# A change to a kernel

A Trainium2 kernel in Tile. Each change is traced through the code before it is run; then its result is given, and at the end why.

## The reference

~~~python
import numpy as np
import jax
import jax.numpy as jnp
def _softmax(x, axis=-1):
    return jax.nn.softmax(x, axis=axis)
def _gelu(x):
    return jax.nn.gelu(x, approximate=True)
def _silu(x):
    return jax.nn.silu(x)
def _sigmoid(x):
    return jax.nn.sigmoid(x)
def _layernorm(x, axis=-1, eps=1e-05):
    m = jnp.mean(x, axis=axis, keepdims=True)
    v = jnp.var(x, axis=axis, keepdims=True)
    return (x - m) / jnp.sqrt(v + eps)
def _scatter_add(tgt, idx, src, axis=0):
    return tgt.at[idx].add(src)
def _segment_sum(src, seg, n):
    return jax.ops.segment_sum(src, seg, n)
kernel_name = 'mk_gnn_resnorm_d1_gnn_r8_82d4e1'
def setup_inputs(seed: int=0):
    np.random.seed(seed)
    _w = jnp.asarray
    def _rec_inputs():
        import jax
        import jax.numpy as jnp
        _gk = jax.random.key(seed)
        x = -0.000202 + 1 * jax.random.normal(jax.random.fold_in(_gk, 1), (12500, 128), jnp.float32)
        src = jax.random.randint(jax.random.fold_in(_gk, 2), (200000,), 0, 12500, jnp.int32)
        dst = jax.random.randint(jax.random.fold_in(_gk, 3), (200000,), 0, 12500, jnp.int32)
        _o = jnp.argsort(dst, stable=True)
        src = src[_o]
        dst = dst[_o]
        edge_attr_42 = 0.000171677 + 1.0001 * jax.random.normal(jax.random.fold_in(_gk, 11), (200000, 42), jnp.float32)
        edge_weight = jax.random.uniform(jax.random.fold_in(_gk, 13), (200000,), jnp.float32, 0.0, 0.999998)
        node_vec = jax.random.uniform(jax.random.fold_in(_gk, 14), (12500,), jnp.float32, 0.0, 0.999994)
        return (x, src, dst, edge_attr_42, edge_weight, node_vec)
    x, src, dst, edge_attr_42, edge_weight, node_vec = _rec_inputs()
    def _L0_gnn_setup():
        import jax, jax.numpy as jnp
        import numpy as np
        NODE_EMB_DIM = 16
        NUM_REL = 10
        def _rgcn_layer(x, src, dst, edge_type, w_rel, root, bias):
            N = x.shape[0]
            seg = dst * NUM_REL + edge_type
            xs = x[src]
            sums = jax.ops.segment_sum(xs, seg, num_segments=N * NUM_REL)
            cnt = jax.ops.segment_sum(jnp.ones(seg.shape, x.dtype), seg, num_segments=N * NUM_REL)
            mean = (sums / jnp.maximum(cnt, 1.0)[:, None]).reshape(N, NUM_REL, -1)
            return jnp.einsum('nrd,rdo->no', mean, w_rel) + x @ root + bias
        key = jax.random.key(seed)
        ks = jax.random.split(key, 10)
        N, E, C = (6250, 100000, 128)
        s = 1.0 / np.sqrt(C).astype(np.float32)
        x = jax.random.normal(ks[0], (N, C), jnp.float32)
        last_update = jax.random.uniform(ks[1], (N,), jnp.float32)
        t = jax.random.uniform(ks[2], (E,), jnp.float32)
        msg = jax.random.normal(ks[3], (E, 2 * NODE_EMB_DIM + NUM_REL), jnp.float32)
        w_rel1 = jax.random.normal(ks[4], (NUM_REL, C, C), jnp.float32) * s
        root1 = jax.random.normal(ks[5], (C, C), jnp.float32) * s
        b1 = jnp.zeros((C,), jnp.float32)
        w_rel2 = jax.random.normal(ks[6], (NUM_REL, C, C), jnp.float32) * s
        root2 = jax.random.normal(ks[7], (C, C), jnp.float32) * s
        b2 = jnp.zeros((C,), jnp.float32)
        edge_index = jax.random.randint(ks[8], (2, E), 0, N, dtype=jnp.int32)
        return dict(x=x, last_update=last_update, t=t, msg=msg, w_rel1=w_rel1, root1=root1, b1=b1, w_rel2=w_rel2, root2=root2, b2=b2, edge_index=edge_index)
    _L0_gnn_all = _L0_gnn_setup()
    _L0_gnn_in = {k: v for k, v in _L0_gnn_all.items() if k in ('w_rel1', 'root1', 'b1', 'w_rel2', 'root2', 'b2')}
    del _L0_gnn_all
    return {'x': x, 'src': src, 'dst': dst, 'edge_attr_42': edge_attr_42, 'edge_weight': edge_weight, 'node_vec': node_vec, 'L0_gnn_w_rel1': _L0_gnn_in['w_rel1'], 'L0_gnn_root1': _L0_gnn_in['root1'], 'L0_gnn_b1': _L0_gnn_in['b1'], 'L0_gnn_w_rel2': _L0_gnn_in['w_rel2'], 'L0_gnn_root2': _L0_gnn_in['root2'], 'L0_gnn_b2': _L0_gnn_in['b2']}
def reference(x, src, dst, edge_attr_42, edge_weight, node_vec, L0_gnn_w_rel1, L0_gnn_root1, L0_gnn_b1, L0_gnn_w_rel2, L0_gnn_root2, L0_gnn_b2):
    import jax
    import jax.numpy as jnp
    def _L0_gnn_ref(x, last_update, t, msg, w_rel1, root1, b1, w_rel2, root2, b2, edge_index):
        import jax, jax.numpy as jnp
        import numpy as np
        NODE_EMB_DIM = 16
        NUM_REL = 10
        def _rgcn_layer(x, src, dst, edge_type, w_rel, root, bias):
            N = x.shape[0]
            seg = dst * NUM_REL + edge_type
            xs = x[src]
            sums = jax.ops.segment_sum(xs, seg, num_segments=N * NUM_REL)
            cnt = jax.ops.segment_sum(jnp.ones(seg.shape, x.dtype), seg, num_segments=N * NUM_REL)
            mean = (sums / jnp.maximum(cnt, 1.0)[:, None]).reshape(N, NUM_REL, -1)
            return jnp.einsum('nrd,rdo->no', mean, w_rel) + x @ root + bias
        src, dst = (edge_index[0], edge_index[1])
        edge_type = jnp.argmax(msg[:, NODE_EMB_DIM:-NODE_EMB_DIM], axis=1).astype(jnp.int32)
        h = jax.nn.relu(_rgcn_layer(x, src, dst, edge_type, w_rel1, root1, b1))
        return _rgcn_layer(h, src, dst, edge_type, w_rel2, root2, b2)
    edge_index = jnp.stack([src, dst])
    x = _layernorm(x + _L0_gnn_ref(x, node_vec, edge_weight, edge_attr_42, L0_gnn_w_rel1, L0_gnn_root1, L0_gnn_b1, L0_gnn_w_rel2, L0_gnn_root2, L0_gnn_b2, edge_index), axis=-1)
    return x
_drawn_inputs = setup_inputs
def setup_inputs(seed=0):
    import zlib
    import numpy as np
    out = dict(_drawn_inputs(seed))
    spreads = {'L0_gnn_b1': (0.0, 0.1), 'L0_gnn_b2': (0.0, 0.386)}
    factors = {}
    for name, (base, spread) in spreads.items():
        noise = np.random.default_rng([zlib.crc32(name.encode()), seed]).standard_normal(out[name].shape)
        drawn = base * np.exp(spread * noise) if base else spread * noise
        out[name] = jnp.asarray(drawn.astype(out[name].dtype))
    for name, factor in factors.items():
        out[name] = (out[name] * factor).astype(out[name].dtype)
    return out
~~~

## The kernel

This version passes the check below. Parts that the changes do not touch are left out, as marked.

~~~python
from contextlib import ExitStack
import concourse.bass as bass
import concourse.tile as tile
from concourse import bass_isa, mybir
from concourse.bass import ds
from concourse.masks import make_identity
from concourse._compat import with_exitstack
F32 = mybir.dt.float32
BF16 = mybir.dt.bfloat16
I32 = mybir.dt.int32
AF = mybir.ActivationFunctionType
ALU = mybir.AluOpType
AX = mybir.AxisListType
PSUM = bass.MemoryType.PSUM
DRAM = bass.MemoryType.DRAM
DVE = mybir.EngineType.DVE
SP = mybir.EngineType.SP
P = 128
NREL = 10
EMB = 16
RS = 32
WN = 12
KW = NREL * WN
# ... lines 24 to 26 left out
QB = 4
# ... lines 28 to 37 left out
CT = 128
YB = 512
RN = 2 * YB
RT = 11
REACH = 560
SIGMAS = 4.25
BN = 2 * P
KSEEN = (3, 43)
KGAP = 44
# ... lines 47 to 54 stand in the diff
TOPN = (1 << 14) - 1
OFF = 80
EDGE = 2 * OFF + WN
RW = RN + EDGE
W = 128
# ... lines 60 to 63 left out
def rgcn_resnorm_kernel(ctx: ExitStack, tc: tile.TileContext, x, src, dst, attr, w_rel1, root1, b1,
                        w_rel2, root2, b2, out):
    nc = tc.nc
    N, C = x.shape
# ... lines 68 to 75 left out
    NPAD = N + W
    starts = list(range(0, N - YB - 2 * P, BN))
    starts += [*range(starts[-1] + BN, N - P, P), N - P]
    lap = N // RN * RN
    assert lap in starts
    NBLK = len(starts)
    ranges = [[(a, b - a) for a, b in zip(starts, starts[1:] + [N])]]
    def done_after(k):
        if k == NBLK - 1:
# ... lines 85 to 99 left out
    K0, K1 = KSEEN
# ... lines 101 to 103 left out
    NX = T0 + RT
    ER = RT * P
# ... lines 106 to 114 left out
        to, at = [], base
# ... lines 116 to 167 left out
    while u < NT2:
        n, w = group_at(u, UX if u < UX else NT2)
        groups2.append((u, n, w))
        u += n
    width_of = {u + j: w for u, n, w in groups2 for j in range(n)}
    const = ctx.enter_context(tc.tile_pool(name="const", bufs=1))
    dram = ctx.enter_context(tc.tile_pool(name="dram", bufs=1, space=DRAM))
    fin = ctx.enter_context(tc.tile_pool(name="fin", bufs=1))
    small = ctx.enter_context(tc.tile_pool(name="small", bufs=2))
    ps_f = ctx.enter_context(tc.tile_pool(name="ps_f", bufs=2, space=PSUM))
    hD = dram.tile([N, C], F32, name="hD")
    hT = dram.tile([C, N], F32, name="hT")
    XH = dram.tile([2 * N, 2 * C], F32, name="XH")
    YD = dram.tile([(N + 1) * NREL, C], F32, name="YD")
    by_node = YD.rearrange("(n r) c -> n (r c)", r=NREL)
    SD = dram.tile([C, NREL, N], F32, name="SD")
# ... lines 184 to 187 left out
    keep = fast.enter_context(tc.tile_pool(name="keep", bufs=1))
    rows_ = fast.enter_context(tc.tile_pool(name="rows", bufs=2))
    lasting = fast.enter_context(tc.tile_pool(name="lasting", bufs=1))
    gathers = [lasting.tile([P, GQ * C], F32, name=f"g{i}") for i in range(GB)]
    hots_ = [lasting.tile([P, YB], F32, name=f"oh{i}") for i in range(OB)]
    staged = [lasting.tile([P, HB * C], F32, name=f"ys{i}") for i in range(2)]
    turn_of_ = {"g": 0, "oh": 0, "ys": 0}
    def next_of(kind, of):
        turn_of_[kind] += 1
        return of[(turn_of_[kind] - 1) % len(of)]
    first_layer = ExitStack()
    ps_z = first_layer.enter_context(tc.tile_pool(name="ps_z", bufs=1, space=PSUM))
# ... lines 200 to 207 stand in the diff
    wE = keep.tile([P, NT], F32, name="wE")
    moved = keep.tile([P, 2 * G], I32, name="moved")
    movedf = keep.tile([P, 2 * G], F32, name="movedf")
    cc = keep.tile([P, 2, NREL, RW], F32, name="cc")
    def chunk_rows(c):
# ... lines 213 to 232 left out
    def turned(t, c, shift=0):
        t0 = max(0, c * CT - shift)
        p = c * CT + chunk_rows(c) - t0
        p = min(p, CT - shift if c == 0 else CT) if c < NCH - 1 else p
        pt = ps_f.tile([P, YB], F32, name="pf")
        nc.tensor.transpose(pt[:, :p], t[:p], ident[:p, :p])
        return pt, t0, p
# ... lines 240 to 276 left out
    at = [0]
# ... lines 278 to 286 left out
    eps = const.tile([P, 1], F32, name="eps")
# ... lines 288 to 320 left out
        early(0, nc.vector.tensor_scalar(lows, lows, float(P), None, op0=ALU.mult))
# ... lines 322 to 346 left out
    def row_limits():
        tiles = keep.tile([P, RT], F32, name="tiles")
# ... lines 349 to 362 left out
        nc.vector.tensor_tensor(tiles, tiles, tiles, op=ALU.mult)
# ... lines 364 to 377 left out
        nc.vector.scalar_tensor_tensor(m, idx, float(NREL), m, op0=ALU.mult, op1=ALU.add)
# ... lines 379 to 387 left out
    def tile_limits():
# ... lines 389 to 394 left out
        for to, first in zip(reach_of, (low_of, high_of)):
            nc.vector.memset(to, 0.0)
            for i, t in enumerate(first):
# ... lines 398 to 408 left out
        nc.vector.tensor_scalar(b, b, float(STEP * RT), float(STEP * (T0 + RT) + OFF + WN), op0=ALU.mult, op1=ALU.add)
        nc.vector.tensor_scalar(b, b, float(N - 1), -1.0, op0=ALU.min, op1=ALU.mult)
        nc.vector.tensor_scalar(b, b, float(TOPN), None, op0=ALU.add)
        yield 1
# ... lines 413 to 419 stand in the diff
            later(nc.sync.dma_start(t, ro))
            rsb.append(t)
            t = const.tile([P, 1], F32, name=f"b{l}")
            later(nc.sync.dma_start(t, bi.rearrange("(c o) -> c o", o=1)))
            bsb.append(t)
# ... lines 425 to 459 left out
    def types_out(c, got):
# ... lines 461 to 463 left out
        d_i, ty, _ = got
# ... lines 465 to 518 left out
            pc = ps_f.tile([P, 4, P], F32, name="pf")
# ... lines 520 to 541 left out
    def prepared(c):
# ... lines 543 to 559 left out
        at = keys_turned(c, got, d_f)
# ... lines 561 to 573 left out
        held = [pc]
        del pc
        at = weights_turned(c, held)
        yield LAND
        weights_out(c, at)
    def block(k):
        n0, n = ranges[-1][k]
        return n0, n, [(t, min(P, n - t * P)) for t in range(-(-n // P))]
    def rows_dma(sb, dr, k, store):
        n0, n, _ = block(k)
        full = n // P
        pairs = []
        if full:
            pairs.append((sb[:, :full], dr[n0:n0 + full * P, :].rearrange("(t p) c -> p t c", p=P)))
        if n % P:
            pairs.append((sb[:n % P, full], dr[n0 + full * P:n0 + n, :]))
        for a, b in pairs:
            nc.sync.dma_start(b, a) if store else nc.sync.dma_start(a, b)
    zero = const.tile([P, YB], F32, name="zero")
    home = [prep]
    hbs = {}
    def rows_in(k):
        if home[0] is prep:
            if k == NBLK - 1:
                xb = fin.tile([P, 1, C], F32, name="xbe")
            else:
                hbs[k] = prep.tile([P, 2, 2 * C], F32, name=f"hb{k % 2}")
                xb = hbs[k][:, :, :C]
        else:
            xb = home[0].tile([P, 3, C], F32, name="xb")
        rows_dma(xb, x, k, False)
        return xb
    def features_in(k, l, xb):
        n0, n, subs = block(k)
        last = "e" if k == len(ranges[-1]) - 1 else ""
        fT = fin.tile([P, (len(subs) if last else 3) * P], F32, name="fT" + last)
# ... lines 610 to 612 left out
        pt = ps_f.tile([P, YB], F32, name="pf")
# ... lines 614 to 617 left out
    def summed(fT, k, l):
        n0, n, subs = block(k)
        po = ps_f.tile([P, YB], F32, name="pf")
# ... lines 621 to 629 left out
    def block_rows(a, k, l):
        n0, n, subs = block(k)
        pr = ps_f.tile([P, 4, C], F32, name="pf")
# ... lines 633 to 641 left out
    def spans(k):
        n = block(k)[1]
        return [(p, slice(a, b)) for p, a, b in ((P, 0, n // P), (n % P, n // P, -(-n // P))) if p and b > a]
    def normed(k, xb, pr, held=None):
        v = held[0] if held else home[0].tile([P, 3, C], F32, name="v")
        mv = small.tile([P, 4, 2], F32, name="mv")
        rstd = small.tile([P, 4], F32, name="rstd")
        _, n, subs = block(k)
        for p, s in spans(k):
            nc.vector.tensor_tensor(v[:p, s], pr[:p, s], xb[:p, s], op=ALU.add)
        for t, h in subs:
            st = small.tile([P, nc.vector.BN_STATS_DIM], F32, name="st")
            nc.vector.bn_stats(st[:h], v[:h, t, :])
            nc.vector.bn_aggr(mv[:h, t, :], st[:h])
        for p, s in spans(k):
            nc.scalar.activation(rstd[:p, s], mv[:p, s, 1], AF.Sqrt, bias=eps[:p])
            nc.vector.reciprocal(rstd[:p, s], rstd[:p, s])
        o = held[1] if held else home[0].tile([P, 3, C], F32, name="o")
        for t, h in subs:
            nc.vector.tensor_scalar(o[:h, t, :], v[:h, t, :], mv[:h, t, 0:1], rstd[:h, t:t + 1],
                                    op0=ALU.subtract, op1=ALU.mult)
        rows_dma(o, out, k, True)
    HELD = "clamped to a node on the chip"
    def cleared(l, k, h):
        n0, n, _ = block(k)
        o = n0 % RN
        H = NREL // 2
        nc.scalar.activation(cc[:, l, h * H:(h + 1) * H, o:o + n], zero[:, None, :n].to_broadcast([P, H, n]), AF.Copy)
    def sums_stored(k):
        n0, n, _ = block(k)
        o = n0 % RN
        nc.sync.dma_start(SD[:, :, n0:n0 + n], cc[:, 1, :, o:o + n])
# ... lines 674 to 682 left out
    def projected(k, l, sums, w=None, f=None, po=None):
        n = block(k)[1]
        if po is None:
            po = ps_f.tile([P, YB], F32, name="pf")
# ... lines 687 to 700 left out
    def offsets(row, t0, n, limits, ring=True):
# ... lines 702 to 706 left out
        vals = nc.values_load_multi_w_load_instructions(
            row, engines=[DVE], min_val=min(a for a, _ in lims), max_val=max(b for _, b in lims),
# ... lines 709 to 720 left out
    class Later:
        def __init__(self):
            self.due = []
        def at(self, t, f):
            self.due.append((t, f))
        def run(self, t):
            while True:
                now = [d for d in self.due if d[0] <= t]
                if not now:
                    return
                for d in now:
                    self.due.remove(d)
                    d[1](t)
        def job(self, t, g, unit):
            def step(t):
                wait = next(g, None)
                if wait is not None:
                    self.at(t + wait * unit, step)
            self.at(t, step)
    ALL, ONE, TWO = slice(0, 2), slice(0, 1), slice(1, 2)
    END = 1 << 30
    def table_rows(a):
        n = min(2 * YB, N - a)
        h = n // P * P
        nc.scalar.dma_start(XH[a:a + n, :C], x[a:a + n, :])
        if h:
            nc.scalar.dma_start(XH[a:a + h, C:].rearrange("(t p) c -> p t c", p=P),
                                zero[:, None, :C].to_broadcast([P, h // P, C]))
        if n - h:
            nc.scalar.dma_start(XH[a + h:a + n, C:], zero[:n - h, :C])
    def layer_1():
        todo = Later()
        done = 0
        zps, ohs, xbs, fTs = {}, {}, {}, {}
        offs, row = None, None
        def finish(k, t):
            if k < NBLK - 2:
                todo.run(END)
            if k not in fTs:
                xbs[k] = rows_in(k)
                fTs[k] = features_in(k, 0, xbs[k])
            u = QB if t < NT else 0
            v = u // 2
            o = block(k)[0] % RN
            po = [projected(k, 0, cc[:, 0, :, o:o + block(k)[1]], rsb[0], fTs[k])]
            both = has_sums(k)
# ... lines 767 to 775 stand in the diff
                yb = yb_ if u else next_of("zp", fixed)
                nc.tensor.matmul(yb[:h, :m], fin_a[k][:, b * P:b * P + h], wsb[1][:, r:r + m // C, :], start=True, stop=True)
                unkept.append(lambda: projected_kept(yb, b, h, r))
            def projected_kept(yb, b, h, r):
                ys = next_of("ys", staged)
                m = min(HB, NREL - r) * C
                nc.scalar.activation(ys[:h, :m], yb[:h, :m], AF.Copy)
                n0 = block(k)[0] + 1 + b * P
                nc.sync.dma_start(by_node[n0:n0 + h, r * C:r * C + m], ys[:h, :m])
                if (b, r) == groups[-1][::2]:
                    fin_a.pop(k)
            def rows_out(_):
                a = fin_a[k]
                pr = ps_f.tile([P, 4, C], F32, name="pf")
                n0, n, subs = block(k)
                for i, h in subs:
                    nc.tensor.transpose(pr[:h, i, :], a[:, i * P:i * P + h], ident)
                po.append(pr)
            def rows_kept(_):
                pr = po.pop()
                hb = hbs.pop(k)
                for p, s in spans(k):
                    nc.scalar.activation(hb[:p, s, C:], pr[:p, s], AF.Copy)
                rows_dma(hb, XH[N:], k, True)
            def features_kept(_):
                n0, n, _ = block(k)
                nc.sync.dma_start(hT[:, n0:n0 + n], fin_a[k][:, :n])
            groups = [(b, h, r) for b, h in block(k)[2] for r in range(0, NREL, HB)]
            if k <= K1:
                todo.at(t + v, rows_out)
                todo.at(t + 2 * v, rows_kept)
# ... lines 807 to 809 left out
            for j, (b, h, r) in enumerate(groups):
                i = 2 + j if k <= K1 else 1 + j
                todo.at(t + i * u, lambda _, b=b, h=h, r=r: projected_rows(b, h, r))
            todo.at(t + (i + 1) * u, kept_rows)
            if reused:
                todo.at(t + 2 * u, lambda t: cleared(0, k, 0))
                todo.at(t + 3 * u, lambda t: cleared(0, k, 1))
            if both:
                todo.at(t + u, lambda _: sums_stored(k))
            if k == NBLK - 1:
                todo.run(t)
                todo.run(END)
            if both and reused:
                w = 5
                todo.at(t + w * u, lambda t: cleared(1, k, 0))
                todo.at(t + (w + 1) * u, lambda t: cleared(1, k, 1))
            if k + 1 < NBLK - 1:
                def fetch(t):
                    xbs[k + 1] = rows_in(k + 1)
                def turn(t):
                    n0, n, subs = block(k + 1)
                    pt = ps_f.tile([P, YB], F32, name="pf")
                    for i, h in subs:
                        nc.tensor.transpose(pt[:, i * P:i * P + h], xbs[k + 1][:h, i, :], ident[:h, :h])
                    po.append(pt)
                def turned_kept(t):
                    n0, n, subs = block(k + 1)
                    pt = po.pop()
                    fTs[k + 1] = fin.tile([P, 3 * P], F32, name="fT")
                    nc.scalar.activation(fTs[k + 1][:, :n], pt[:, :n], AF.Copy)
                todo.at(t + u, fetch)
# ... lines 841 to 895 stand in the diff
                unkept.pop()()
        fin_a = {}
        yb_ = ps_z.tile([P, YB], F32, name="yb")
        xbs[0] = rows_in(0)
        fTs[0] = features_in(0, 0, xbs[0])
        jobs = Later()
        for c in range(1, NCH):
            jobs.job(max(0, (c - 1) * CP - 3) * QB, prepared(c), QB)
        jobs.job(80 * QB, tile_limits(), 2 * QB)
        jobs.job(180 * QB, row_limits(), 2 * QB)
        for n, a in enumerate(range(0, N, 2 * YB)):
            jobs.at((1 + n * 5 // 2) * QB, lambda t, a=a: table_rows(a))
        jobs.at(0, lambda t: nc.scalar.dma_start(YD[:NREL], zero[:NREL, :C]))
        cuts = sorted({NX, NT, *(t for t in seen_from.values() if t > NX)})
        for a, b in zip(cuts, cuts[1:]):
            for m in range(a, b, G):
                jobs.at(max(0, a // QB - 14) * QB, lambda t, m=m, e=min(b, m + G): shifted_rows(m, e, limit_of(m)))
        jobs.at(90 * QB, lambda t: by_relation(T0, NX, limit_of(T0)))
        for n, a in enumerate(range(0, T0, 2 * G)):
            jobs.at((92 + 2 * n) * QB, lambda t, a=a: by_relation(a, min(T0, a + 2 * G)))
        for i, a in enumerate(range(0, NREL * RW, YB)):
            def wipe(t, a=a):
                m = min(YB, NREL * RW - a)
                nc.scalar.activation(cc[:, 1].rearrange("p r n -> p (r n)")[:, a:a + m], zero[:, :m], AF.Copy)
            jobs.at((2 + i) * QB, wipe)
        used = {}
        turn_of_["zp"] = 0
        fixed = [ps_z.tile([P, YB], F32, name=f"zp{i}") for i in range(4)]
        for p in range(-AHEAD, NPT + BEHIND):
# ... lines 925 to 930 left out
            if p < NPT:
                t0, n = parts[p]
                plain = t0 + n <= NX
                if not plain or p % 2 == 0:
                    g = next_of("g", gathers if plain else gathers[:NEAR])
                if not plain:
                    turn = used[id(g)] = 1 - used.get(id(g), 1)
# ... lines 938 to 949 left out
            def products(g, oh, slot, a, b):
                n = parts[p][1]
                for j in range(a, min(b, n)):
# ... lines 953 to 955 left out
                    zp, o = zps[p, j // 2], j % 2 * 2 * KW
# ... lines 957 to 959 left out
            def sums(a, b, then=None):
# ... lines 961 to 965 left out
                if not a and t0 % CT == 0:
                    row = rows_.tile([1, CT], I32, name="row")
# ... lines 968 to 1030 left out
    comp = fast.enter_context(tc.tile_pool(name="comp", bufs=1))
    home[0] = comp
    ps_y = fast.enter_context(tc.tile_pool(name="ps_y", bufs=1, space=PSUM))
    banks = [ps_y.tile([P, YB], F32, name=f"zy{i}") for i in range(3)]
# ... lines 1035 to 1045 left out
    FIRST = 2 * NREL * RW - N - W
    acc2 = every[:, FIRST:]
    packed = comp.tile([P, -(-NT2 // P), 2 * P], F32, name="packed")
    edge = STEP * (T0 + RT * SPLIT)
    def brought_together(ready, first):
        EW = P + ER
        spans_ = {}
        at = 0
# ... lines 1054 to 1056 left out
        A, X, Y, K, S, V = (spans_[n] for n in "AXYKSV")
# ... lines 1058 to 1060 left out
        turn = flat[:, at + ER // 2:at + ER].bitcast(BF16)
# ... lines 1062 to 1077 left out
        for r, _ in sections[1:]:
# ... lines 1079 to 1090 left out
            pt = ps_f.tile([P, YB], F32, name="pf")
# ... lines 1092 to 1099 left out
        before = mask[:NR, :ER].bitcast(F32)
# ... lines 1101 to 1117 left out
        po = ps_f.tile([P, YB], F32, name="pf")
        nc.tensor.matmul(po[:NR, :3], tri[:NR, :NR], f[:NR, :3], start=True, stop=True)
        nc.vector.scalar_tensor_tensor(before, before, float(LOW), K, op0=ALU.mult, op1=ALU.add)
# ... lines 1121 to 1170 left out
        both = bass.AP(A.tensor, A.offset, [A.ap[0], [far, 2], [1, EW]])
# ... lines 1172 to 1183 left out
            pp = ps_f.tile([P, YB], F32, name="pf")
# ... lines 1185 to 1194 left out
        for _ in head:
# ... lines 1196 to 1216 left out
        ps = ps_f.tile([P, YB], F32, name="pf")
# ... lines 1218 to 1234 left out
        for u, n, _ in groups2:
# ... lines 1236 to 1254 left out
        pk = ps_f.tile([P, YB], F32, name="pf")
# ... lines 1256 to 1270 left out
        pw = ps_f.tile([P, YB], F32, name="pf")
# ... lines 1272 to 1275 left out
    def flagged():
        pf = ps_f.tile([P, YB], F32, name="pf")
# ... lines 1278 to 1281 left out
    def layer_2():
# ... lines 1283 to 1285 left out
        def taken_in_turns(mean):
            rest = [list(walk) for walk in walks]
            order = []
            while sum(u[2] for u in order) < LEAD:
                order.append(rest[0].pop(0))
            end = []
            while sum(u[2] for u in end) < LAST:
                end.insert(0, rest[0].pop())
            owed = 0.0
            while rest[0] or rest[1]:
# ... lines 1296 to 1298 left out
                u = rest[l].pop(0)
                order.append(u)
                owed = min(owed + u[2] * (mean - 3 * u[3] / u[2] - 125), mean)
            return order + end
        mean = 125
        while not (order := taken_in_turns(mean)):
            mean += 1
        bunches = [(False, t, min(QB, b - t), WN) for a, b in ((T0, NX), (0, T0)) for t in range(a, b, QB)]
        plain = len(bunches)
        bunches += order
        NB = len(bunches)
        issued = [0]
        for _, _, n, _ in bunches:
            issued.append(issued[-1] + n)
        NG = issued[-1]
        def reach(b):
            second, t0, n, w = b
# ... lines 1316 to 1321 stand in the diff
        NB2 = len(cuts)
        touching = [[p for p, (lo, hi) in enumerate(reaches) if lo < a + n and hi > a] for a, n in ranges[-1]]
        done_at = [1 + max(t) for t in touching]
        first_at = [min(t) for t in touching]
        AH, BE = 3, 2
        todo, jobs, between = Later(), Later(), Later()
        finals = sorted(range(NB2), key=lambda k: (done_at[k], k))
        heavy = [k for k in finals if block(k)[0] + block(k)[1] > first_sum]
        opening = issued[plain - AH]
        due_at = [issued[max(0, first_at[k] - AH - 2)] for k in range(NB2)]
        for j, k in enumerate(heavy):
            due_at[k] = min(due_at[k], opening + 12 * j - 12)
        begin = sorted(range(NB2), key=lambda k: (due_at[k], k))
        xs = [comp.tile([P, 2, C], F32, name=f"x{i}") for i in range(3)]
        vs = [every[:, FIRST - 4 * BN:FIRST - 3 * BN].rearrange("p (t c) -> p t c", c=C)]
        os_ = [comp.tile([P, 2, C], F32, name=f"o{i}") for i in range(2)]
        hs = [every[:, FIRST - (i + 1) * BN:FIRST - i * BN] for i in range(3)]
        held = [every[:, i * NREL * BN:(i + 1) * NREL * BN].rearrange("p (r n) -> p r n", r=NREL) for i in range(2)]
        turn_of_.update(x=0, v=0, o=0, h=0, sd=0)
        xbs, fTs, sds = {}, {}, {}
        whole, alone = set(), []
        def features_in_turn(j):
            if j < NB2:
                k = begin[j]
                n0, n, _ = block(k)
                fTs[k] = next_of("h", hs)
                nc.sync.dma_start(fTs[k][:, :n], hT[:, n0:n0 + n])
        def begun(j):
            k = begin[j]
            n0, n, _ = block(k)
            po = ps_f.tile([P, YB], F32, name="pf")
            nc.tensor.matmul(po[:, :n], rsb[1], fTs.pop(k)[:, :n], start=True, stop=True)
            nc.scalar.activation(acc2[:, n0:n0 + n], po[:, :n], AF.Identity, bias=bsb[1])
# ... lines 1355 to 1361 stand in the diff
                k = heavy[j]
                n0, n, _ = block(k)
                sds[k] = next_of("sd", held)
                nc.sync.dma_start(sds[k][:, :, :n], SD[:, :, n0:n0 + n])
# ... lines 1366 to 1372 stand in the diff
                    sds.pop(k)
                    seen_in(j + 2)
            def added(_):
                assert k in begin[:begins]
                nc.vector.tensor_tensor(acc2[:, n0:n0 + n], acc2[:, n0:n0 + n], po[:, :n], op=ALU.add)
# ... lines 1378 to 1393 stand in the diff
        for j in range(3):
            features_in_turn(j)
        for j in range(3):
            rows_in_turn(j)
        nc.vector.memset(acc2[:, N:], 0.0)
# ... lines 1399 to 1403 left out
        gs, ohs, zps, offs = {}, {}, {}, {}
        used_ = {}
        ready = set()
        wanted = list(dict.fromkeys(c for second, t0, n, _ in bunches if second for c in (t0 // P, (t0 + n - 1) // P)))
        jobs.job(0, brought_together(ready, wanted), QB)
        made = i = ended = begins = 0
        opened = None
        for p in range(-AH, NB + BE):
            if p == plain - AH:
# ... lines 1413 to 1421 stand in the diff
                second, t0, n, w = bunches[p + AH]
                keys, weights = (keyB, wB) if second else (keyE, wE)
                assert not second or {t0 // P, (t0 + n - 1) // P} <= ready
                ohs[p + AH] = hots(keys[:, t0:t0 + n], weights[:, t0:t0 + n], columns, n, w)
            if p == -AH:
                jobs.run(0)
            while begins < NB2 and due_at[begin[begins]] <= i:
                begun(begins)
                begins += 1
            if p < 0:
                continue
# ... lines 1433 to 1439 stand in the diff
                        turn = used_[id(g)] = 1 - used_.get(id(g), 1)
                    at = GQ - 1 - made % GQ if turn else made % GQ
                    made += 1
                    t = t0 + j
                    if second:
                        gathered(g, at, YD[:, :], idxB[:, t:t + 1], 1)
                    else:
                        gathered(g, at, YD[:NREL * (limit_of(t) + 1), :] if t >= T0 else YD[:, :], idxE[:, t:t + 1], 1)
# ... lines 1448 to 1454 stand in the diff
                i = issued[p + 1]
            if flag is None and i >= NG - 28 * QB:
                assert not jobs.due
                flagged()
                flag = i
            elif flag is not None and not flag_value and i >= flag + 20 * QB:
                flag_value.append(flag_loaded())
            jobs.run(i)
            if opened is None and wanted[0] in ready:
# ... lines 1464 to 1471 stand in the diff
                        if second:
                            m = min(GB2, (UX if t < UX else NT2) - t)
                            assert {t // P, (t + m - 1) // P} <= ready
                            vals = offsets(rowB[:, t:t + m], t, m, bounds2, False)
                        else:
                            m = min(GB2, (NX if t >= T0 else T0) - t)
                            vals = offsets(rowP[:, t:t + m], t, m, bounds, False)
# ... lines 1479 to 1490 stand in the diff
    flag = layer_2()
    in_order.close()
    fast.close()
    gp = ctx.enter_context(tc.tile_pool(name="gp", bufs=2))
# ... lines 1495 to 1498 left out
    def window(b0, k):
        return nc.s_assert_within(b0 + k * W, 0, N - 1, skip_runtime_bounds_check_because=(
# ... lines 1501 to 1581 left out
    def g_messages(l):
        def messages(st):
            _, v, g, ty = st
# ... lines 1585 to 1608 left out
    with tc.If(flag > 0):
# ... lines 1610 to 1612 left out
        for l, table in enumerate((x, hD)):
            nc.vector.memset(acc, 0.0)
            each_tile(g_before(table), [(g_look, g_messages(l)), (g_add, None)])
            for k in range(NBLK):
                xb = rows_in(k)
                pr = block_rows(summed(features_in(k, l, xb), k, l), k, l)
# ... lines 1619 to 1622 left out
def kernel(**inputs):
# ... lines 1624 to 1630 left out
    for name in _INS:
        a = _np.ascontiguousarray(inputs[name])
        arrays[f"in_{name}_dram"] = a
        args.append(nc.dram_tensor(f"in_{name}_dram", a.shape, _mybir.dt.from_np(a.dtype), kind="ExternalInput").ap())
    shape = _np.shape(inputs["x"])
    args.append(nc.dram_tensor("out_0_dram", shape, _mybir.dt.float32, kind="ExternalOutput").ap())
# ... lines 1637 to 1640 left out
~~~

## The check

Each version is built for the chip and then run in the instruction-level simulator with its race detector on. The run must end, and the outputs must be finite and agree with the reference within bounds. A version can fail by a data race, a semaphore race, a deadlock, NaN or inf, wrong values, a read of memory that it has not written, or a refusal by the build. The simulator fills memory that was never written with NaN and refuses most reads of bytes that still belong to an earlier tile. Tile gives a tile its slot at its first write; tiles of one tag take their slots in the order in which the code first writes them, while other ready work may be reordered; a deadlock over slots is found when the kernel is built. The race detector takes semaphore waits and drains, with what follows from them, as order. Queue order serves between TensorE's matmuls and transposes, except in the row-tile case below; on another engine it does not order a compute instruction's write after an earlier compute instruction's read, whatever the distance. It also counts as data races, when nothing orders them, two engines on one PSUM bank and 32-partition quadrant, reads included; two matmuls from different row tiles of one tiling mode into one bank and quadrant; and two Pool instructions in which different Q7 cores both read or both write the same 16 partitions, the cores being counted from each operand's start partition. A wait on an engine's compute instruction covers its earlier compute instructions. Most reads of SBUF or PSUM bytes last written under another tensor's name are refused, padding included.

## Change 1, to the kernel above

~~~diff
--- before.py
+++ after.py
@@ -47,8 +47,9 @@
 HB = 4
 SPLIT = 64
 LEAD = 40
+RUSH = 32
 LAST = 40
-READY = 7
+READY = 5
 NEAR = 4
 GAPW = 112
 LOW = 1 << 13
@@ -200,8 +201,7 @@
     ps_c = first_layer.enter_context(tc.tile_pool(name="ps_c", bufs=1, space=PSUM))
     prep = first_layer.enter_context(tc.tile_pool(name="prep", bufs=1))
     eqp = first_layer.enter_context(tc.tile_pool(name="eqp", bufs=2))
-    w1_ident = const.tile([P, NREL + 1, C], F32, name="w1")
-    ident = w1_ident[:, NREL, :]
+    ident = const.tile([P, P], F32, name="ident")
     make_identity(nc, ident)
     idxE = keep.tile([P, NT], I32, name="idxE")
     keyE = keep.tile([P, NT], F32, name="keyE")
@@ -413,7 +413,7 @@
     wsb, rsb, bsb = [], [], []
     def weights_in():
         for l, (wr, ro, bi) in enumerate(((w_rel1, root1, b1), (w_rel2, root2, b2))):
-            t = w1_ident[:, :NREL, :] if l else const.tile([P, NREL, C], F32, name="w0")
+            t = const.tile([P, NREL, C], F32, name=f"w{l}")
             later(nc.sync.dma_start(t, wr.rearrange("r d o -> d r o")))
             wsb.append(t)
             t = const.tile([P, C], F32, name=f"root{l}")
@@ -767,9 +767,6 @@
             reused = starts[k] + RN < N
             assert not reused or t + 7 * u <= (starts[k] + RN - OFF - WN) // STEP
             fin_a[k] = shifted(po.pop(), k, 0)
-            if u and k <= K1:
-                spread(k, t, both, reused)
-                return
             def projected_rows(b, h, r):
                 kept_rows()
                 m = min(HB, NREL - r) * C
@@ -841,55 +838,6 @@
                 w = 2 if k == NBLK - 3 else 5
                 todo.at(t + w * u, turn)
                 todo.at(t + (w + 1) * u, turned_kept)
-        def spread(k, t, both, reused):
-            n0, n, subs = block(k)
-            assert n == BN and len(subs) == 2 and k + 1 < NBLK - 1
-            held = {}
-            def sums_out():
-                if both:
-                    sums_stored(k)
-                xbs[k + 1] = rows_in(k + 1)
-            def unit(b, r):
-                a = fin_a[k][:, b * P:(b + 1) * P]
-                end = r + HB if r + HB < NREL else NREL + 1
-                held[b, r] = yb = yb_ if b != (r > HB) else ps_f.tile([P, YB], F32, name="pf")
-                nc.tensor.matmul(yb[:, :(end - r) * C], a, w1_ident[:, r:end, :], start=True, stop=True)
-            def unit_out(b, r):
-                yb = held.pop((b, r))
-                m = min(HB, NREL - r) * C
-                if r + HB >= NREL:
-                    nc.scalar.activation(hbs[k][:, b, C:], yb[:, m:m + C], AF.Copy)
-                ys = next_of("ys", staged)
-                nc.scalar.activation(ys[:, :m], yb[:, :m], AF.Copy)
-                row = n0 + 1 + b * P
-                nc.sync.dma_start(by_node[row:row + P, r * C:r * C + m], ys[:, :m])
-            def rows_out():
-                rows_dma(hbs.pop(k), XH[N:], k, True)
-                nc.sync.dma_start(hT[:, n0:n0 + n], fin_a[k][:, :n])
-            def turn():
-                for b, h in block(k + 1)[2]:
-                    nc.tensor.transpose(yb_[:, b * P:b * P + h], xbs[k + 1][:h, b, :], ident[:h, :h])
-            def turned():
-                m = block(k + 1)[1]
-                fTs[k + 1] = fin.tile([P, 3 * P], F32, name="fT")
-                nc.scalar.activation(fTs[k + 1][:, :m], yb_[:, :m], AF.Copy)
-            steps = [(4, sums_out), (6, lambda: unit(0, 8)), (8, lambda: unit_out(0, 8)),
-                     (8, lambda: unit(1, 8)), (10, lambda: unit_out(1, 8)), (10, rows_out)]
-            if reused:
-                steps += [(12, lambda: cleared(0, k, 0))]
-            steps += [(14, turn), (16, turned)]
-            if reused:
-                steps += [(16, lambda: cleared(0, k, 1))]
-            steps += [(18, lambda: unit(0, 0)), (20, lambda: unit_out(0, 0))]
-            if both and reused:
-                steps += [(20, lambda: cleared(1, k, 0))]
-            steps += [(22, lambda: unit(1, 0)), (24, lambda: unit_out(1, 0))]
-            if both and reused:
-                steps += [(24, lambda: cleared(1, k, 1))]
-            steps += [(26, lambda: unit(0, 4)), (28, lambda: unit_out(0, 4)),
-                      (30, lambda: unit(1, 4)), (32, lambda: unit_out(1, 4)), (32, lambda: fin_a.pop(k))]
-            for i, f in steps:
-                todo.at(t + i, lambda _, f=f: f())
         unkept = []
         def kept_rows(_=None):
             if unkept:
@@ -1316,6 +1264,16 @@
             r = [(bounds2 if second else bounds)(t) for t in range(t0, t0 + n)]
             return min(lo for lo, _ in r), max(hi for _, hi in r) + w
         reaches = [reach(b) for b in bunches]
+        TOGETHER = 8
+        bank_of, cols, tiles = [], YB, 0
+        for p, (second, _, n, w) in enumerate(bunches):
+            m = w if second else n * w
+            if cols + m > YB or tiles + n > TOGETHER or p in (plain - 3, plain) or p >= NB - 4:
+                bank_of.append((bank_of[-1][0] + 1 if bank_of else 0, 0))
+                cols, tiles = m, n
+            else:
+                bank_of.append((bank_of[-1][0], cols))
+                cols, tiles = cols + m, tiles + n
         cuts = list(range(0, N, BN)) + [a for a in range(0, N, P) if abs(a - edge) < BN]
         cuts = sorted(set(cuts))
         ranges.append([(a, b - a) for a, b in zip(cuts, cuts[1:] + [N])])
@@ -1355,7 +1313,7 @@
             features_in_turn(j + 3)
         def rows_in_turn(j):
             if j < NB2:
-                xbs[finals[j]] = next_of("x", xs)
+                xbs[finals[j]] = xs[j % len(xs)]
                 rows_dma(xbs[finals[j]], x, finals[j], False)
         def seen_in(j):
             if j < len(heavy):
@@ -1366,7 +1324,7 @@
         def seen(j, i):
             k = heavy[j]
             n0, n, _ = block(k)
-            po = alone[0]
+            po = alone[j % 2]
             def one(r):
                 nc.tensor.matmul(po[:, :n], wsb[1][:, r, :], sds[k][:, r, :n], start=(r == 0), stop=(r == NREL - 1))
                 if r == NREL - 1:
@@ -1378,16 +1336,62 @@
                 whole.add(k)
             for r in range(NREL):
                 between.at(i + 2 * r // 3, lambda _, r=r: one(r))
-            between.at(i + 9, added)
-        def finish(j):
+            between.at(i + 20, added)
+        free_from, unscaled = [0], []
+        def finish(j, i):
             k = finals[j]
             n0, n, subs = block(k)
             assert k in whole or k not in heavy
-            pr = ps_f.tile([P, 4, C], F32, name="pf")
-            for b, h in subs:
-                nc.tensor.transpose(pr[:h, b, :], acc2[:, n0 + b * P:n0 + b * P + h], ident)
-            normed(k, xbs.pop(k), pr, (next_of("v", vs), next_of("o", os_)))
-            rows_in_turn(j + 3)
+            held = {}
+            def turned_rows(i):
+                held["pr"] = pr = ps_f.tile([P, 4, C], F32, name="pf")
+                for b, h in subs:
+                    nc.tensor.transpose(pr[:h, b, :], acc2[:, n0 + b * P:n0 + b * P + h], ident)
+                del pr
+                if jobs.due or i >= NG - RUSH:
+                    measured(i)
+                else:
+                    todo.at(i + 9, measured)
+            def measured(i):
+                while unscaled:
+                    unscaled[0](i)
+                pr, xb = held.pop("pr"), xbs.pop(k)
+                held["v"] = v = next_of("v", vs)
+                held["mv"] = mv = small.tile([P, 4, 2], F32, name="mv")
+                held["rstd"] = rstd = small.tile([P, 4], F32, name="rstd")
+                for p, s in spans(k):
+                    nc.vector.tensor_tensor(v[:p, s], pr[:p, s], xb[:p, s], op=ALU.add)
+                for b, h in subs:
+                    st = small.tile([P, nc.vector.BN_STATS_DIM], F32, name="st")
+                    nc.vector.bn_stats(st[:h], v[:h, b, :])
+                    nc.vector.bn_aggr(mv[:h, b, :], st[:h])
+                for p, s in spans(k):
+                    nc.scalar.activation(rstd[:p, s], mv[:p, s, 1], AF.Sqrt, bias=eps[:p])
+                rows_in_turn(j + 3)
+                unscaled.append(scaled)
+                if i < NG - RUSH:
+                    todo.at(i + 4, scaled)
+                else:
+                    scaled(i)
+            def scaled(_):
+                if scaled not in unscaled:
+                    return
+                unscaled.remove(scaled)
+                v, mv, rstd = (held.pop(a) for a in ("v", "mv", "rstd"))
+                o = next_of("o", os_)
+                for p, s in spans(k):
+                    nc.vector.reciprocal(rstd[:p, s], rstd[:p, s])
+                for b, h in subs:
+                    nc.vector.tensor_scalar(o[:h, b, :], v[:h, b, :], mv[:h, b, 0:1], rstd[:h, b:b + 1],
+                                            op0=ALU.subtract, op1=ALU.mult)
+                rows_dma(o, out, k, True)
+            if i >= NG - RUSH:
+                todo.run(END)
+                turned_rows(i)
+            else:
+                at = max(i + 8, free_from[0])
+                free_from[0] = at + 11
+                todo.at(at, turned_rows)
         rowP = comp.tile([1, 2 * CT], I32, name="rowP")
         for c in range(2):
             nc.sync.dma_start(rowP[:, c * CT:(c + 1) * CT], b_i[c:c + 1, :])
@@ -1413,9 +1417,9 @@
                 assert wanted[0] in ready
                 masking.close()
                 ps_n = fast.enter_context(tc.tile_pool(name="ps_n", bufs=1, space=PSUM))
-                banks[:] = [next_of("zp", banks) for _ in banks] + [ps_n.tile([P, YB], F32, name=f"zq{j}") for j in range(2)]
+                banks[:] = [next_of("zp", banks) for _ in banks] + [ps_n.tile([P, YB], F32, name="zq")]
                 turn_of_["zp"] = 0
-                alone.append(ps_n.tile([P, YB], F32, name="alone"))
+                alone += [ps_n.tile([P, YB], F32, name=f"alone{j}") for j in range(2)]
                 for j in range(len(heavy)):
                     seen(j, i + 6 + 12 * j)
             if p + AH < NB:
@@ -1433,7 +1437,7 @@
             if p < NB:
                 second, t0, n, w = bunches[p]
                 oh = ohs.pop(p)
-                zps[p] = zp = next_of("zp", banks)
+                zp, col = zps[p] = (next_of("zp", banks) if not bank_of[p][1] else zps[p - 1][0]), bank_of[p][1]
                 for j in range(n):
                     if made % GQ == 0:
                         g = next_of("g", gathers)
@@ -1448,7 +1452,7 @@
                     gs[j] = g, at
                 for j in range(n):
                     g, at = gs.pop(j)
-                    o = 0 if second else j * w
+                    o = col if second else col + j * w
                     nc.tensor.matmul(zp[:, o:o + w], g[:, at * C:(at + 1) * C], oh[:, j * w:(j + 1) * w],
                                      start=not second or j == 0, stop=not second or j == n - 1)
                     between.run(issued[p] + j + 1)
@@ -1464,8 +1468,15 @@
                 opened = i
                 for j in range(2):
                     seen_in(j)
-            for q in [q for q in sorted(zps) if q <= p - (1 if p >= NB - 4 else BE)]:
+            if p >= NB - 4:
+                due = [q for q in sorted(zps) if q < p]
+            else:
+                due = [q for q in sorted(zps) if bank_of[q][0] <= bank_of[p][0] - 2]
+                if p >= plain:
+                    due = due[:max(2, sum(bank_of[q][0] <= bank_of[p][0] - 3 for q in due))]
+            for q in due:
                 second, t0, n, w = bunches[q]
+                zp, col = zps.pop(q)
                 for j in range(1 if second else n):
                     t = t0 + j
                     if (second, t) not in offs:
@@ -1479,12 +1490,11 @@
                         offs = {k: v for k, v in offs.items() if k[0] and (k[1] >= UX) != (t >= UX)}
                         offs.update({(second, t + d): v for d, v in enumerate(vals)})
                     s = acc2[:, ds(offs[second, t], w)]
-                    nc.vector.tensor_tensor(s, s, zps[q][:, j * w:(j + 1) * w], op=ALU.add)
-                del zps[q]
+                    nc.vector.tensor_tensor(s, s, zp[:, col + j * w:col + (j + 1) * w], op=ALU.add)
             todo.run(i)
             summed_to = min(zps, default=min(p + 1, NB))
             while ended < NB2 and done_at[finals[ended]] <= summed_to and (finals[ended] in whole or finals[ended] not in heavy):
-                finish(ended)
+                finish(ended, i)
                 ended += 1
         assert not jobs.due and not todo.due and not between.due and ended == NB2
         return flag_value[0]
~~~

### Trace

1. The hunks, in order.
 - Constants: `RUSH = 32` is new and `READY` goes 7 to 5.
 - `ident` becomes its own `[P, P]` const tile; `w1` becomes a plain `[P, NREL, C]` tile.
 - Layer 1: `spread` and its call go, so blocks with `k <= K1` take the general path (`yb_`, `ps_f`, `staged`, `hb0/hb1`).
 - Layer 2: `bank_of` packs several bunches into one PSUM bank, up to 8 tiles.
 - `rows_in_turn` indexes `xs[j % 3]`; `alone` has two banks, with `added` at +20.
 - `finish` is split into `turned_rows`, `measured` and `scaled`, run by `todo`.
 - Banks: one `zq` and two `alone`. The drain rule is by bank number, and `finish` takes `i`.

2. Const tiles. `w1_ident` held 11*128*4 = 5632 bytes per partition; now 512 + 5120 = 5632. The names `ident`, `w0` and `w1` are distinct tags in a `bufs=1` pool. `make_identity(nc, ident)` writes before the first transpose, and the DMA in `weights_in` writes `w1` before `wsb[1]` is read. The only printed use of the identity as weights was in `spread`, which is removed. This closes.

3. Layer 1 without `spread`, with u = 4 and v = 2. For a 256-row block, `groups` has 2 * 3 = 6 entries. `rows_out` is at t+2, `rows_kept` at t+4, the projections at t+8 to t+28, and the last `kept_rows` at t+32. Does `hbs.pop(k)` meet the next block's tile? `fetch` at t+4 is inserted after `rows_kept`, and it makes `hb{(k+1)%2}`, another tag. Does `yb_` get overwritten before it is kept? `projected_rows` begins with `kept_rows()`, which emits the copy of the previous group first. Closed.

4. Clears in layer 1: `cleared(0, ...)` at t+8 and t+12, `cleared(1, ...)` at t+20 and t+24, with `sums_stored` at t+4 before the latter. `t + 7 * u <= ...` asserts a limit of t+28, beyond the last clear. If `todo.run(END)` flushes, entries run in insertion order; `sums_stored` is inserted before `cleared(1, ...)`, and `turn` before `turned_kept`. Both `po` uses then pair correctly. The `hT` store for these blocks stands among lines 807 to 809, left out; `features_kept` is printed just above, but its call is unseen.

5. `ps_f` in layer 1: `turn` holds one "pf" tile from t+20 to t+24, where `spread` used `yb_`. `prepared` holds the "pf" tile in `at` over `yield LAND`. With two slots, a third first write waits for `turned_kept`, which needs its own transposes. A cycle would need more than the printed lines show. A small risk remains.

6. `bank_of` by hand. Plain bunches: n = 4, w = 12, m = 48. p=0 opens bank 0 at column 0, p=1 takes column 48 (8 tiles), p=2 opens bank 1. A column is 0 exactly when a bank opens, since m > 0, so `next_of("zp", banks) if not bank_of[p][1] else zps[p - 1][0]` reads a live entry: nothing in the current bank is due, since `due` needs `bank_of[q][0] <= bank_of[p][0] - 2`. `cols + m > YB` keeps an output inside 512 columns.

7. Bank reuse with three banks. Bank b takes the buffer of b-3. The last bunch of bank b-1 has already emitted the drain of every q in banks <= b-3. Closed.
 At p = plain-3 a new bank b0 is forced and the list is rotated oldest first with `turn_of_["zp"] = 0`. b0 takes the buffer of b0-3 and b0+1 that of b0-2, drained during b0. b0+2 (forced at p = plain) takes that of b0-1, drained during b0+1, since p = plain-1 is still below `plain`. b0+3 is `zq`.

8. Reuse with four banks, p >= plain. The limit `due[:max(2, sum(... <= bank_of[p][0] - 3 ...))]` always drains all of banks <= b-3, so bank b+1 finds b-3 drained. For p >= NB-4 every bunch opens its own bank and all q < p are drained. At p = NB the branch never reads `bank_of[p]`. `due` is a sorted prefix, so `offs` is still filled in order.

9. Do several accumulation groups in one bank clear each other? A second-phase group has `start` at j = 0 and `stop` at j = n-1, and its n matmuls are emitted before the next bunch starts. The Trainium skill says a first matmul clears the bits of the whole bank on the quadrants it writes, but not the data, and that matmuls start and complete in program order. A finished group's data survives; the next group overwrites only its own columns. Interleaving would need PE reordering inside one bank, and Tile keeps two TensorE instructions on one bank in queue order. The `seen` matmuls go to `alone`, another bank. Closed.

10. Bank conflicts between engines: DVE reads a packed bank only two or more banks later, and Tile orders any same-bank pair of PE and DVE. PSUM total: `ps_f` 2, `zy` 3, `zq` 1, `alone` 2 = 8, the same as before.

11. `alone[j % 2]`: matmuls of seen j run at base+12j to base+12j+6, the add at +20; j+2 starts at +24, after the add was emitted. `seen_in(j + 2)` still follows r = 9 of j. `added` later only makes `k in begin[:begins]` easier. `whole` is also set later, and `finish` still waits for it.

12. `finish` in the middle. `at = max(i + 8, free_from[0])`, slots 11 apart; `measured` at +9, `scaled` at +4 more. `measured` flushes `unscaled` first, so the single `v` buffer is read by the earlier `scaled` before it is rewritten; the queued call then returns at `if scaled not in unscaled`. One `pr` is held for 9 tiles while `begun` uses the second "pf" slot briefly. While `jobs.due`, `measured` runs at once, so `brought_together` does not lose the slot. `acc2` columns of block k are final by `done_at`, so a late transpose reads the same sums.

13. `finish` at the end. `todo.run(END)` passes t = END, so `turned_rows` and `measured` complete at once. Insertion order may run `turned_rows(j+1)` before a pending `measured(j)`. Then `xs[j % 3]` matters: `measured(j+1)` loads j+4 into slot (j+1)%3, its own. Could j+3 be needed before `measured(j)` fetched it, a KeyError on `xbs.pop`? That needs three blocks queued behind one pending `measured`. In the plain phase blocks complete about every 30 tiles, against a spacing of 11. Only a dense cluster just before NG-32 would do it; the walk order depends on lines left out. Low risk.

14. Last trips: after i >= NG-32 each finish flushes and runs wholly, so `not todo.due` holds; stale `scaled` entries leave through the last `todo.run(END)`. Each `measured` writes `mv`, `rstd` and `v` before `scaled` reads them, all over `spans(k)`; operands are the same kinds as in `normed`. DVE reads one PSUM input (`pr`) in the add.

15. `READY = 5` is used only in lines left out.

16. Weighing. No certain fault was met. The remaining doubts are a slot cycle on "pf" (step 5), a cluster at the end (step 13) and the unseen use of `READY`. The riskiest new access is the packed PSUM bank with many groups, closed by bunch-after-bunch emission and the drain of all banks <= b-3. The forecast is a pass.

Verdict before the run: it passes the check (chance of passing: 77 in 100).

### Result

The version passed the check. It also gave the right result on a Trainium2 chip.

## Why change 1 passed

A near version produced NaN or inf:

~~~text
output 0 (12500, 128): relative error nan (under 2e-2 is asked for); farthest at (5888, 0): nan for 1.3286223411560059; 59904 of 1600000 elements are not finite
~~~

From that version to this one (the hunks that bear on the fault; 15 others are left out):

~~~diff
--- before.py
+++ after.py
@@ -1395,6 +1352,8 @@
                     measured(i)
                 else:
-                    todo.at(i + 6, measured)
+                    todo.at(i + 9, measured)
             def measured(i):
+                while unscaled:
+                    unscaled[0](i)
                 pr, xb = held.pop("pr"), xbs.pop(k)
                 held["v"] = v = next_of("v", vs)
@@ -1410,7 +1369,13 @@
                     nc.scalar.activation(rstd[:p, s], mv[:p, s, 1], AF.Sqrt, bias=eps[:p])
                 rows_in_turn(j + 3)
+                unscaled.append(scaled)
                 if i < NG - RUSH:
                     todo.at(i + 4, scaled)
+                else:
+                    scaled(i)
             def scaled(_):
+                if scaled not in unscaled:
+                    return
+                unscaled.remove(scaled)
                 v, mv, rstd = (held.pop(a) for a in ("v", "mv", "rstd"))
                 o = next_of("o", os_)
@@ -1423,9 +1388,8 @@
             if i >= NG - RUSH:
                 todo.run(END)
-                for f in (turned_rows, scaled):
-                    f(i)
+                turned_rows(i)
             else:
                 at = max(i + 8, free_from[0])
-                free_from[0] = at + 9
+                free_from[0] = at + 11
                 todo.at(at, turned_rows)
         rowP = comp.tile([1, 2 * CT], I32, name="rowP")
~~~

It could most easily have broken at the hand-over from `measured` to `scaled`. In `finish`, only `scaled` issues `rows_dma(o, out, k, True)`; the other printed one is in `normed`, which `finish` no longer calls.

In the near version, `measured` queues it only under `if i < NG - RUSH:`, and the direct `scaled` call in `for f in (turned_rows, scaled):` serves only the block being finished. A `turned_rows` or `measured` still queued when `todo.run(END)` fires gets `t = END`. A `measured` simply due at `i >= NG - RUSH` also fails the test. In both cases nothing scales or stores that block. No assertion notices, because `not todo.due` still holds.

The message fits. 59904 / 128 = 468 rows = 256 + 212: likely one full block from row 5888 = 23 * 256, and the last one, 12500 - 48 * 256 = 212 rows. The rows were never written, and the check fills unwritten memory with NaN. The message does not name the blocks.

The passing version's `unscaled.append(scaled)` and `else: scaled(i)` give every `measured` its `scaled`. `while unscaled:` flushes an earlier one before `v` is rewritten, and `if scaled not in unscaled: return` stops a second run. The deciding rule comes from the code: where a stage is queued or called only by the one before it, each queued stage must queue or call the next one on every branch.

The trace in hindsight. No single step decided it. Steps 12 to 14 came nearest: they found the flush and the early return, but step 13 stops at "`turned_rows` and `measured` complete at once" and never quotes `else: scaled(i)`, the deciding line. Step 16 ranked the packed bank first; its closing in steps 7 to 9 holds.

Step 6 is false in "Plain bunches: n = 4": the range `(T0, NX)` has `RT = 11` tiles, so its bunches have 4, 4 and 3, the last with m = 36. Bank 1 still opens at p=2, as 8 + 3 exceeds 8. Step 10 is false at the tail in "only two or more banks later": for `p >= NB - 4` every `q < p` is drained, so the bank just before is read one bank later, as step 8 itself implies. The order that Tile keeps between the two engines on one bank still covers that read.

Step 13's "about every 30 tiles" is a guess beyond the plain phase. Steps 4 and 15 rested on left-out lines. The result settles the doubts of steps 5, 13 and 15 for these inputs.

To carry over. When one routine is split into queued stages with an early-flush path, check for each stage, under both the normal and the flush time argument, that the final store is still issued exactly once.
